# A change to a kernel

A Trainium2 kernel in raw Bass. Each change is traced through the code before it is run; then its result is given, and at the end why.

## The inputs

The reference program's inputs, by name, type and shape:

~~~text
L0_attn_x: float32 [2, 512, 256]
L0_attn_w_qkv: float32 [768, 256]
L0_attn_w_out: float32 [256, 256]
L0_ffn_Wg: float32 [16, 256]
L0_ffn_W1: float32 [16, 176, 256]
L0_ffn_W3: float32 [16, 176, 256]
L0_ffn_W2: float32 [16, 256, 176]
L0_ffn_Ws1: float32 [352, 256]
L0_ffn_Ws3: float32 [352, 256]
L0_ffn_Ws2: float32 [256, 352]
L0_c: float32 [2, 256]
L0_wmod: float32 [256, 1536]
L1_attn_Wq: float32 [256, 256]
L1_attn_bq: float32 [256]
L1_attn_Wk: float32 [16, 256]
L1_attn_bk: float32 [16]
L1_attn_Wv: float32 [16, 256]
L1_attn_bv: float32 [16]
L1_attn_Wo: float32 [256, 256]
L1_attn_bo: float32 [256]
L1_ffn_w12: float32 [8, 256, 256]
L1_ffn_w3: float32 [8, 256, 128]
L1_ffn_router_w: float32 [8, 256]
L1_ffn_expert_bias: float32 [8]
L1_ffn_sw1: float32 [1024, 256]
L1_ffn_sw2: float32 [1024, 256]
L1_ffn_sw3: float32 [256, 1024]
L1_c: float32 [2, 256]
L1_wmod: float32 [256, 1536]
~~~

## The kernel

This version passes the check below. Parts that the changes do not touch are left out, as marked.

~~~python
from contextlib import ExitStack
import numpy as np
import concourse.bass as bass
from concourse import mybir
F32 = mybir.dt.float32
F32R = mybir.dt.float32r
BF16 = mybir.dt.bfloat16
I32 = mybir.dt.int32
ACT = mybir.ActivationFunctionType
ALU = mybir.AluOpType
X = mybir.AxisListType.X
P = 128
B, S, D = 2, 512, 256
KC = D // P
NT = S // P
H, DH = 16, 16
UNITS = B * H
WIN = 64
KEYS0 = P + WIN
NEG = -2.0 ** 100
EPS = 1e-5
SCALE = DH ** -0.5
VW = 2 * DH
# ... lines 24 to 31 left out
SLOTS = 4
QUADS = UNITS // SLOTS
BQ = QUADS // B
WIDTH1 = [2 * P, 2 * P, 3 * P, 4 * P]
BANK1 = [(0, 0), (0, 2 * P), (1, 0), (2, 0)]
ORDER1 = [0, 1, 3, 2]
SPAN1 = sum((NT - kb) * P for kb in range(NT))
START1 = {kb: sum((NT - j) * P for j in ORDER1[:i]) for i, kb in enumerate(ORDER1)}
O_BANK = [[6, 7], [6, 6]]
Y0_BANK = [[4, 5], [7, 7]]
XT_BANK = [[(4, 5), (6, 7)], [(4, 5), (2, 3)], [(6, 7), (6, 7)], [(7, 0), (2, 3)]]
SPAN0 = NT * KEYS0
EXPERTS = [16, 8]
INTER = [176, 128]
SHARED = [352, 1024]
SHT = [-(-n // P) for n in SHARED]
TILES = [SHT[l] + EXPERTS[l] * INTER[l] // P for l in range(2)]
GR = 16
EG = P // GR
HALVES = [n // EG for n in EXPERTS]
TW = 2 * D + D
SELK = 32
TAIL = [3, 2]
EARLY = 3
EU = 2 * EARLY
CONSTS = 36
RSQRT_MAGIC = float(0x5F3759DF)
def build(nc, io, out):
    ctx = ExitStack()
    with ctx:
        def sb(name, shape, dt=F32):
            return ctx.enter_context(nc.sbuf_tensor(name, shape, dt))
        def sem(name):
            return ctx.enter_context(nc.semaphore(name))
        PS = ctx.enter_context(nc.psum_tensor("PS", [P, 8, 512], F32))
        q_scr = [nc.dram_tensor(f"q{l}_scr", [UNITS, ROWSM, S], F32, kind="Internal").ap() for l in range(2)]
        k0_scr = nc.dram_tensor("k0_scr", [UNITS, 2, DH, S], F32, kind="Internal").ap()
        k1_scr = nc.dram_tensor("k1_scr", [B, 2, DH, S], F32, kind="Internal").ap()
        x = sb("x", [P, B, NT, D])
        ident = sb("ident", [P, P])
        identB = sb("identB", [P, P], BF16)
# ... lines 73 to 80 stand in the diff
        tri = sb("tri", [P, 16, 16])
        ct = sb("ct", [P, 2, KC, B])
        sc = sb("sc", [P, 2, KC, B])
        wmod = [sb(f"wmod{l}", [P, KC, 6 * D]) for l in range(2)]
        modT = sb("modT", [P, 2, 8, B])
        gate = sb("gate", [P, 2, 2, B, D])
        w_raw = sb("w_raw", [P, KC, 3 * D])
        w_flat = w_raw[:, :, :].rearrange("p k n -> p (k n)").rearrange("p (c n) -> p c n", n=D)
        wqkv = [sb(f"wqkv_{n}", [P, KC, 3 * D], F32R) for n in ("hi", "lo")]
        wout = [[sb(f"wout{l}_{n}", [P, OC, D], F32R) for n in ("hi", "lo")] for l in range(2)]
        wq1 = [sb(f"wq1_{n}", [P, KC, D], F32R) for n in ("hi", "lo")]
        wkv1 = sb("wkv1", [P, KC, P + DH])
        wg = [sb(f"wg{l}", [P, KC, EXPERTS[l]]) for l in range(2)]
        bq = sb("bq", [P, KC])
        bqs = sb("bqs", [P, KC])
        bk = sb("bk", [P, 1])
        bv = sb("bv", [P, DH])
        bo = sb("bo", [P, D])
        ebias = sb("ebias", [P, EXPERTS[1]])
        stats = sb("stats", [P, B, NT, 6])
        mv = sb("mv", [P, B, NT, 2])
        ve = sb("ve", [P, B, NT])
        rs = sb("rs", [P, B, NT])
        nt_ = sb("nt", [P, B, NT])
        nm = sb("nm", [P, B, NT])
        xn = sb("xn", [P, NT, D])
        hF = sb("hF", [P, KC, B, S])
        wmodF = [w[:, :, :].rearrange("p k n -> p (k n)") for w in wmod]
        w_rawF = w_raw[:, :, :].rearrange("p k n -> p (k n)")
        hFF = hF[:, :, :, :].rearrange("p k b t -> p (k b t)")
        gsign = hFF[:, 0:2 * B * D]
        cmpA, cmpB = (w.rearrange("p (t a b) -> p t a b", a=16, b=16)
                      for w in (wmod[0][:, :, :].rearrange("p k n -> p (k n)")[:, 0:B * NT * 16 * 16],
                                hF[:, :, :, :].rearrange("p k b t -> p (k b t)")))
        hR = [sb(f"h_{n}", [P, KC, B, S], F32R) for n in ("hi", "lo")]
        qkR = [sb(f"qk_{n}", [P, 4, S], F32R) for n in ("hi", "lo")]
        q0F = hF[:, :, :, :].rearrange("p k b t -> p (k b) t")
        qF = w_raw[:, :, :].rearrange("p k n -> p (k n)").rearrange("p (m t) -> p m t", t=S)
        q1R = [qkR, [w[:, :, :].rearrange("p k n -> p (k n)").rearrange("p (m t) -> p m t", t=S) for w in wqkv]]
        qk = [sb(f"qk_slot{s}", [P, 2 * S + WIN], F32R) for s in range(SLOTS)]
        k1 = sb("k1", [P, B, S], F32R)
        q_masked = sb("q_masked", [P, SLOTS * S], F32R)
        qm = [q_masked[:, s * S:(s + 1) * S] for s in range(SLOTS)]
        V = sb("V", [P, NT, UNITS, DH])
        Vs = [sb(f"V_slot{s}", [P, NT, VW]) for s in range(2 * SLOTS)]
        V1 = sb("V1", [P, NT, B, VW])
        nmx = sb("nmx", [P, UNITS * NT])
        mxT = [sb(f"mxT_{n}", [H * NT, B, P], F32R) for n in ("hi", "lo")]
        pr = [sb(f"pr{s}", [P, SPAN1]) for s in range(2)]
        probs = [[pr[0], pr[1], w_rawF[:, 0:SPAN0], w_rawF[:, SPAN0:], *(wmodF[0][:, i * SPAN0:(i + 1) * SPAN0] for i in range(SLOTS))],
# ... lines 131 to 133 left out
        o_parts = sb("o_parts", [P, 3, S])
# ... lines 135 to 137 left out
        oT = [[w[:, :, :, :].rearrange("p k b t -> p (k b t)").rearrange("p (c t) -> p c t", t=S) for w in hR],
              [w[:, :, :] for w in qkR]]
        mask_raw = pr[1][:, 0:3 * KEYS0 + 3 * P]
# ... lines 141 to 152 left out
        cT = sb("cT", [SELK, B, S], F32R)
# ... lines 154 to 159 left out
        csel_raw = pr[1][0:SELK, 3 * KEYS0 + 3 * P:3 * KEYS0 + 5 * P]
        gact = [pr[b][:, 0:S] for b in range(B)]
        gu = [pr[b][:, S:2 * S] for b in range(B)]
        hid = [xn[:, 2 * b:2 * b + 2, :].rearrange("p t d -> p (t d)") for b in range(B)]
        hidR = [[qkR[a][:, b, :] for a in range(2)] for b in range(B)]
        in_names = ["ct", "wmod0a", "wmod0b", "wmod1", "x0", "x1", "wqkv", "ident", "mask", "csel", "tri", "headmask", "wout0", "wq1",
# ... lines 166 to 177 left out
        modT_taken = sem("modT_taken")
        gate_taken = sem("gate_taken")
        shifts1_taken = sem("shifts1_taken")
        stats_done = sem("stats_done")
        mv_done = sem("mv_done")
        rs_ready = sem("rs_ready")
        xn_ready = [sem(f"xn{b}_ready") for b in range(B)]
        xt_ready = sem("xt_ready")
        h_ready = [sem(f"h{b}_ready") for b in range(B)]
        hi_ready = sem("hi_ready")
        hl_ready = sem("hl_ready")
        proj = sem("proj")
        qhi = sem("qhi")
        qlo = sem("qlo")
        v_taken = sem("v_taken")
        v1_taken = sem("v1_taken")
        q0F_ready = sem("q0F_ready")
        qF_ready = sem("qF_ready")
        scr0_written = [sem(f"scr0_written{m}") for m in range(4)]
        scr1_written = sem("scr1_written")
        k1_loaded = sem("k1_loaded")
        y_ps = sem("y_ps")
        y_gated = sem("y_gated")
        x_new = sem("x_new")
        lg_ps = sem("lg_ps")
        z_ready = sem("z_ready")
        ez_ready = sem("ez_ready")
        cp_ready = sem("cp_ready")
        cT_ps = sem("cT_ps")
        cT_ready = sem("cT_ready")
        cB_ps = sem("cB_ps")
        cB_ready = sem("cB_ready")
        out_written = sem("out_written")
        at = []
# ... lines 212 to 218 stand in the diff
                "w0", "w1", "hi_w", "split", "g", "u", "silu", "gu", "hid", "hi", "lo", "w2",
                "early_hid", "early_lo")})
        ORDER0 = ((0, 1, 2, 3), (0, 2, 1, 3))
        LOOPS = [(TILES[l] - TAIL[l]) // 2 for l in range(2)]
        SPANS = [[(2, LOOPS[0])], [(2, SHT[1] // 2), (SHT[1] // 2, LOOPS[1])]]
        ORDER1Q = (2, 0, 1)
        BANKS1 = ((1, 6, 0, 4), (7, 6, 6, 7))
        PROJECTED1 = ((0, 2), (0, 3), (0, 0), (0, 1), (1, 2), (1, 0), (1, 1), (1, 3))
        def apart(l, i):
            return isinstance(i, int) and (2 <= i < 4 or i > TILES[l] - TAIL[l])
        def weights(l, i, s):
            return fwE[i % 2] if apart(l, i) else fwR[s]
        def tail(l):
            n, first = TAIL[l], TILES[l] - TAIL[l]
            return [(2 * first + k, k // n, first + k % n) for k in range(2 * n)]
        def routed(l, p, s):
            return 2 * p + s >= SHT[l]
        block = ctx.enter_context(nc.Block())
        def store_maxima(eng, l, b):
            for part, done in ((0, "mhi"), (1, "mlo")):
                eng.wait_ge(at[l][done], b + 1)
                eng.dma_start(q_scr[l][b * H:(b + 1) * H, ROWS + part, :].rearrange("u (t q) -> u t q", q=P),
                              mxT[part][:, b, :].bitcast(F32)).then_inc(at[l][f"mw{b}"], 16)
        @block.sync
        def _(sp):
            def load(name, dst, src):
                sp.dma_start(dst, src).then_inc(loaded[name], 16)
            load("ct", ct[:, :, :, :], io["ct"])
            for b in range(B):
                load(f"x{b}", x[:, b, :, :], io["x"][b * S:(b + 1) * S, :].rearrange("(t p) d -> p t d", p=P))
            w0 = io["wmod0"].rearrange("(k p) n -> p k n", p=P)
            load("wmod0a", wmod[0][:, :, 0:2 * D], w0[:, :, 0:2 * D])
            load("ident", ident[:, :], io["ident"])
            load("wqkv", w_raw[:, :, :], io["wqkv"].rearrange("k p n -> p k n"))
            load("wmod0b", wmod[0][:, :, 2 * D:], w0[:, :, 2 * D:])
            load("mask", mask_raw, io["mask"])
# ... lines 255 to 266 left out
            for n, (name, w) in enumerate((("wout0", OC), ("wq1", KC), ("wout1", OC))):
# ... lines 268 to 283 left out
            for b in range(B):
# ... lines 285 to 287 left out
                for i, m in enumerate(ORDER0[b]):
# ... lines 289 to 298 left out
            def load_keys_major(l, u):
                s = u % SLOTS
                if u >= SLOTS:
                    sp.wait_ge(at[l]["st"], u - 3)
                sp.dma_start(qk[s][0:ROWSM, 0:S].bitcast(F32), q_scr[l][u, :, :]).then_inc(at[l][f"qk{s}"], 16)
                if l == 0:
                    rows = k0_scr[u, :, :, :].rearrange("r d t -> (r d) t")
                    for half in range(2):
                        sp.dma_start(qk[s][half * ROWS // 2:(half + 1) * ROWS // 2, S + WIN:].bitcast(F32), rows)\
                            .then_inc(at[l][f"qk{s}"], 16)
            def load_attention(l):
                for b in range(B):
                    sp.wait_ge(at[l][f"mw{b}"], 16 * 2)
# ... lines 312 to 332 left out
            for b in range(B):
                for r in range(2):
                    sp.dma_start(k1[32 * r:32 * r + 32, b, :].bitcast(F32),
# ... lines 336 to 340 left out
            sp.wait_ge(at[0]["st"], UNITS)
            load_attention(1)
            load_ffn_rest(1)
            for b in range(B):
                for i in range(2):
                    sp.wait_ge(x_new, 2 * B * 3 + 2 * b + i + 1)
                    rows = slice(b * S + i * S // 2, b * S + (i + 1) * S // 2)
# ... lines 348 to 351 left out
        def _(pool):
# ... lines 353 to 357 left out
            for tile in [cparts[:, :, :, :], V1[:, :, :, :], zeroR[:, :].bitcast(F32), k1[:, :, :].bitcast(F32), zeroB[:, :]] \
                    + [t[:, :].bitcast(F32) for t in qk] + [t[:, :, :] for t in Vs]:
                nc.gpsimd.memset(tile, 0.0).then_inc(consts, 1)
            pool.wait_ge(loaded["ident"], 16)
            nc.gpsimd.tensor_copy(identB[:, :], ident[:, :]).then_inc(consts, 1)
            pool.wait_ge(loaded["mask"], 16)
            for to, (start, end) in ((0, (0, 2)), (2, (1, 3)), (4, (2, 5))):
                nc.gpsimd.tensor_copy(maskB[:, to * KEYS0:(to + end - start) * KEYS0],
                                      mask_raw[:, start * KEYS0:end * KEYS0]).then_inc(consts, 1)
            pool.wait_ge(loaded["csel"], 16)
            nc.gpsimd.tensor_copy(cselR[:, :, :].rearrange("p h q -> p (h q)"), csel_raw).then_inc(consts, 1)
            pool.wait_ge(consts, CONSTS - 14)
            for tile in [V1[:, :, :, DH:DH + 1]] + [t[:, :, DH:DH + 1] for t in Vs]:
                nc.gpsimd.memset(tile, 1.0).then_inc(consts, 1)
            for i, rows in enumerate([k1[ROWS:ROWSM, :, :]] + [t[ROWS:ROWSM, S + WIN:] for t in qk]):
                pool.wait_ge(consts, CONSTS - 5 + i)
                nc.gpsimd.memset(rows.bitcast(F32), 1.0).then_inc(consts, 1)
            pool.wait_ge(consts, CONSTS)
            for name, pair, raw in (("wout0", wout[0], w_flat[:, 0:OC, :]), ("wq1", wq1, w_flat[:, 0:KC, :]),
                                    ("wout1", wout[1], w_flat[:, 0:OC, :])):
                pool.wait_ge(loaded[name], 16)
                then(nc.gpsimd.tensor_copy(pair[0][:, :, :], raw))
                nc.gpsimd.tensor_tensor(pair[1][:, :, :], raw, pair[0][:, :, :].bitcast(F32), ALU.subtract)\
                    .then_inc(split, 1)
            def ge(s, value):
                if not (isinstance(value, int) and value <= 0):
                    pool.wait_ge(s, value)
            def take_values(g):
                if g >= 2:
                    pool.wait_ge(at[0]["o"], g - 1)
                for s in range(SLOTS):
                    nc.gpsimd.tensor_tensor(Vs[SLOTS * (g % 2) + s][:, :, 0:DH], V[:, :, SLOTS * g + s, :],
                                            zeroR[:, 0:NT * DH].bitcast(F32).rearrange("p (t d) -> p t d", d=DH), ALU.add)\
                        .then_inc(at[0]["vs"], 1)
            def out_low(l, g):
                pool.wait_ge(at[l]["oh"], g + 1)
                b, c = g // BQ, g % BQ
                nc.gpsimd.tensor_tensor(oT[b][1][:, c, :], oN, oT[b][0][:, c, :].bitcast(F32), ALU.subtract)\
                    .then_inc(at[l]["ol"], 1)
            def attention(l):
# ... lines 398 to 410 stand in the diff
                    pool.wait_ge(f[f"w{s}"], 16)
                    pool.wait_ge(f["hi_w"], i + 1)
                else:
                    pool.wait_ge(f["hi_w"], i + 1)
                w = weights(l, i, s)
                nc.gpsimd.tensor_tensor(w[1], fw[s][:, :], w[0].bitcast(F32), ALU.subtract)\
                    .then_inc(f["split"], 1)
            def early_unit(l, u, b):
                f = ff[l]
                pool.wait_ge(f["hi"], u + 1)
                nc.gpsimd.tensor_tensor(hidR[b][1], hid[b], hidR[b][0].bitcast(F32), ALU.subtract)\
                    .then_inc(f["early_lo"], 1)
            for l in range(2):
                attention(l)
                for u in range(EU):
                    early_unit(l, u, u % 2)
                    if u == EARLY - 1:
                        weights_low(l, EARLY, EARLY % 2)
                with pool.Fori(2, LOOPS[l]) as p:
                    for s in range(2):
                        weights_low(l, 2 * p + s, s)
                for i in range(2 * LOOPS[l], TILES[l]):
                    weights_low(l, i, i % 2)
        @block.tensor
        def _(pe):
            def ge(s, value):
                if not (isinstance(value, int) and value <= 0):
                    pe.wait_ge(s, value)
            PASSES = ((0, 0), (0, 1), (1, 0))
            def product(dst, left, right, chunks, **flags):
                n, total = 0, chunks * len(PASSES)
                for c in range(chunks):
                    for a, b in PASSES:
                        ins = nc.tensor.matmul(dst, left(a, c), right(b, c), start=n == 0, stop=n == total - 1)
                        n += 1
                return ins
            def shifts(l, j, bank):
                col = (0, 1, 3, 4)[j // 2] * D + (j % 2) * P
                for k in range(KC):
                    ins = nc.tensor.matmul(PS[:, bank, (l * 8 + j) * B:(l * 8 + j + 1) * B], wmod[l][:, k, col:col + P],
# ... lines 451 to 468 left out
            def gates(l, which=(0, 1)):
# ... lines 470 to 473 left out
                for g in which:
                    for b in range(B):
                        col = (2, 5)[g] * D
                        for k in range(KC):
                            ins = nc.tensor.matmul(PS[:, GATE_BANK[l][g], b * D:(b + 1) * D],
                                                   scb[:, k * B + b, :],
                                                   wmod[l][:, k, col:col + D], start=k == 0, stop=k == KC - 1)
                if 1 in which:
                    ins.then_inc(mod_ps, 1)
            def norm_transposes(n, batches=range(B)):
                for b in batches:
# ... lines 485 to 491 left out
                    if n == 3 and b == 0:
                        pe.wait_ge(at[1]["p"], UNITS - 1)
# ... lines 494 to 502 left out
            def project0(b, m):
# ... lines 504 to 510 left out
                bank = BANK0[b][m]
                if m < 4:
                    product(PS[:, bank, :], lambda a, c: wqkv[a][:, c, m * P:(m + 1) * P],
                            lambda a, c: hR[a][:, c, b, :], KC).then_inc(proj, 1)
                    return
                for j in range(2):
                    t = 2 * (m - 4) + j
                    ins = product(PS[:, bank, j * D:(j + 1) * D], lambda a, c: hR[a][:, c, b, t * P:(t + 1) * P],
                                  lambda a, c: wqkv[a][:, c, 2 * D:3 * D], KC)
                ins.then_inc(proj, 1)
            def project1(b, m):
# ... lines 522 to 529 left out
                elif b and m != 1:
                    pe.wait_ge(qF_ready, {2: 3, 0: 3, 3: 5}[m])
                elif b:
                    pe.wait_ge(qF_ready, 4)
                bank = BANKS1[b][m]
                if m < 2:
                    ins = product(PS[:, bank, :], lambda a, c: wq1[a][:, c, m * P:(m + 1) * P],
                                  lambda a, c: hR[a][:, c, b, :], KC)
                elif m == 2:
                    for c in range(KC):
                        ins = nc.tensor.matmul(PS[:, bank, :], wkv1[:, c, 0:P], hF[:, c, b, :],
                                               start=c == 0, stop=c == KC - 1)
                else:
                    for t in range(NT):
                        for c in range(KC):
                            ins = nc.tensor.matmul(PS[:, bank, t * DH:(t + 1) * DH], hF[:, c, b, t * P:(t + 1) * P],
                                                   wkv1[:, c, P:], start=c == 0, stop=c == KC - 1)
                ins.then_inc(proj, 1)
            def filler(count, bank):
                for _ in range(count):
                    nc.tensor.matmul(PS[:, bank, :], zeroB[:, :], maskB[:, 0:S], start=True, stop=True)
            def scores(l, g, s, b):
                a = at[l]
                u = 4 * g + s
                ge(a["qm"], u + 1)
                if l == 0:
                    k = qkR[0][:, bass.ds(2 + (g - BQ * b) // 2, 1), :].rearrange("p m t -> p (m t)")
                    for t in range(NT):
                        bank, col = 2 * (s % 2) + t // 2, (t % 2) * KEYS0
                        if t % 2 == 0:
                            ge(a["mxd"], 2 * (u - 2) + t // 2 + 1)
                            nc.tensor.matmul(PS[:, bank, 0:2 * KEYS0], identB[:, :], mask0[t // 2], start=True, stop=True)
                        before = WIN * (t > 0)
                        ins = nc.tensor.matmul(PS[:, bank, col + WIN - before:col + KEYS0], qm[s][:, t * P:(t + 1) * P],
                                               k[:, t * P - before:(t + 1) * P], start=False, stop=True,
                                               skip_group_check=True)
                        if t % 2:
                            ins.then_inc(a["s"], 1)
                    return
                ge(a["mxd"], 3 * (u - 1))
                first = 3 * (s % 2)
                def products(qt):
                    bank, col = BANK1[qt]
                    nc.tensor.matmul(PS[:, first + bank, col:col + WIDTH1[qt]], qm[s][:, qt * P:(qt + 1) * P],
                                     q1R[b][0][:, 2, 0:WIDTH1[qt]], start=col == 0, stop=True, skip_group_check=col > 0)
# ... lines 575 to 581 stand in the diff
                masked(1).then_inc(a["s"], 1)
                products(2)
                products(3)
                masked(2).then_inc(a["s"], 1)
                masked(3).then_inc(a["s"], 1)
            def max_rows(l, b):
                a = at[l]
                pe.wait_ge(a["mxd"], (2, 3)[l] * H * (b + 1))
                if b:
                    pe.wait_ge(a["mlo"], 1)
                nc.tensor.transpose(PS[0:H * NT, MAX_BANK[l], 0:P], nmx[:, b * H * NT:(b + 1) * H * NT], ident[:, :])\
                    .then_inc(a["mt"], 1)
            def local_maxima(beside):
                pe.wait_ge(consts, CONSTS)
                pe.wait_ge(qlo, 4)
                for b in range(B):
                    if b:
                        pe.wait_ge(v_taken, 2)
                        filler(8, 4)
                    pe.wait_ge(qhi, (4, 6)[b])
                    for s in range(SLOTS):
                        scores(0, BQ * b, s, b)
                        for work in beside[b][s]:
                            work()
                    if b:
                        max_rows(0, 0)
                        pe.wait_ge(qhi, 4 * B)
                    with pe.Fori(BQ * b + 1, BQ * (b + 1)) as g:
                        for s in range(SLOTS):
                            scores(0, g, s, b)
                max_rows(0, 1)
            def causal_maxima():
                later = {1: (0, 1), 3: (1, 2), 5: (1, 0), 7: (1, 1), 9: (1, 3)}
                project1(0, 2)
# ... lines 616 to 622 left out
                for i in range(H):
                    if i == 1:
                        pe.wait_ge(v1_taken, 1)
                    elif i == 8:
                        pe.wait_ge(qhi, 4 * B + 3)
                    scores(1, i // SLOTS, i % SLOTS, 0)
                    if i in later:
                        project1(*later[i])
                pe.wait_ge(qhi, 4 * B + 6)
                pe.wait_ge(v1_taken, 2)
                for s in range(SLOTS):
                    scores(1, BQ, s, 1)
                    if s % 2:
                        gates(1, (s // 2,))
                pe.wait_ge(gate_taken, 4)
                max_rows(1, 0)
                with pe.Fori(BQ + 1, 2 * BQ) as g:
                    for s in range(SLOTS):
                        scores(1, g, s, 1)
                filler(7, 7)
                max_rows(1, 1)
            def keys_major(l, u):
                a = at[l]
                s, b = u % SLOTS, u // H
                pe.wait_ge(a[f"qk{s}"], (48, 16)[l] * (u // SLOTS + 1))
                if u >= 2:
                    pe.wait_ge(a["p"], u - 1)
                if l == 0:
                    for kb in range(NT):
                        bank, col = 2 * (s % 2) + kb // 2, (kb % 2) * KEYS0
                        if kb % 2 == 0:
                            nc.tensor.matmul(PS[:, bank, 0:2 * KEYS0], identB[:, :], mask0T, start=True, stop=True)
                        ins = nc.tensor.matmul(PS[:, bank, col:col + KEYS0], qk[s][:, S + WIN + kb * P:S + WIN + (kb + 1) * P],
                                               qk[s][:, kb * P:kb * P + KEYS0], start=False, stop=True,
                                               skip_group_check=True)
                    ins.then_inc(a["st"], 1)
                    return
                first = 3 * (s % 2)
# ... lines 661 to 681 stand in the diff
                        if l == 0:
                            col, n = kb * KEYS0, min(KEYS0, S - kb * P)
                            v = Vs[slot][:, kb, :]
                        else:
                            col, n = START1[kb], S - kb * P
                            v = V1[:, kb, g // BQ, :]
                        ins = nc.tensor.matmul(PS[s * VW:(s + 1) * VW, O_BANK[l][g % 2], kb * P:kb * P + n], v,
                                               probs[l][slot][:, col:col + n],
                                               start=kb == 0, stop=kb == NT - 1, skip_group_check=True,
                                               tile_position=(0, s * VW))
                if blocks[-1] == NT - 1:
                    ins.then_inc(a["o"], 1)
            def project_out(l, b, chunks, first, tiles=range(NT)):
                for t in tiles:
                    bank = Y1_BANK + t // 2 if b else Y0_BANK[l][t // 2]
                    dst = PS[:, bank, (t % 2) * D:(t % 2 + 1) * D]
                    for c in chunks:
                        for i, (a, w) in enumerate(PASSES):
                            start = first and c == chunks[0] and i == 0
                            ins = nc.tensor.matmul(dst, oT[b][a][:, c, t * P:(t + 1) * P], wout[l][w][:, c, :],
                                                   start=start, stop=c == OC - 1 and i == len(PASSES) - 1,
                                                   skip_group_check=not first)
                    if t % 2 and chunks[-1] == OC - 1:
                        ins.then_inc(y_ps, 1)
            def values_pass(l):
                if l == 0:
                    shifts_rest0()
                    gates(0)
                else:
                    filler(10, 7)
                for s in range(2):
                    keys_major(l, s)
                pe.wait_ge(at[l]["mlo"], B)
                if l == 0:
                    pe.wait_ge(gate_taken, 2)
                for s in range(2, SLOTS):
                    keys_major(l, s)
                for g in range(1, QUADS):
                    keys_major(l, SLOTS * g)
                    keys_major(l, SLOTS * g + 1)
                    values(l, g - 1, (0,))
                    keys_major(l, SLOTS * g + 2)
# ... lines 724 to 727 left out
                    keys_major(l, SLOTS * g + 3)
                    if g == BQ + 1:
                        pe.wait_ge(split, (1, 3)[l])
                        pe.wait_ge(at[l]["ol"], BQ)
# ... lines 732 to 741 left out
            def out_projection(l):
                zero(Y1_BANK, Y1_BANK + 1)
                pe.wait_ge(at[l]["ol"], QUADS - 1)
                project_out(l, 1, range(OC - 1), False)
                pe.wait_ge(at[l]["ol"], QUADS)
                project_out(l, 1, range(OC - 1, OC), False)
            def logits(l, b):
                E = EXPERTS[l]
# ... lines 750 to 772 left out
            def zero(*banks):
                for bank in banks:
                    nc.tensor.matmul(PS[:, bank, :], zeroB[:, :], maskB[:, 0:S], start=True, stop=True)
            def ffn(l):
                f = ff[l]
                n = 2 * l + 1
                def down(u, b, w):
# ... lines 780 to 783 left out
                    for t in range(NT):
                        for i, (a, v) in enumerate(PASSES):
                            ins = nc.tensor.matmul(PS[:, 2 * b + t // 2, (t % 2) * D:(t % 2 + 1) * D],
                                                   hidR[u % 2 if isinstance(u, int) else b][a][:, t * P:(t + 1) * P],
                                                   w[v][:, 2 * D:], start=False, stop=True, skip_group_check=True)
                    ins.then_inc(f["w2"], 1)
                def up(u, b, w, tile, halves=(0, 1)):
                    ge(f["split"], tile + 1)
                    for i in halves:
                        if i == 0:
                            ge(f["silu"], u)
                        elif isinstance(u, int) and u <= EU:
# ... lines 796 to 867 left out
        def _(act):
# ... lines 869 to 905 left out
            def mask_q(l, b, g, s):
                a = at[l]
# ... lines 908 to 913 left out
            def mask_first(l, b):
                act.wait_ge(qhi, 4 * b + 2)
                act.wait_ge(loaded["headmask"], 16)
                for s in range(SLOTS):
                    mask_q(l, b, BQ * b, s)
            def mask_rest(l, b):
                with act.Fori(BQ * b + 1, BQ * (b + 1)) as g:
                    for s in range(SLOTS):
                        mask_q(l, b, g, s)
            def max_high(l, b):
                a = at[l]
# ... lines 925 to 946 left out
            act.wait_ge(at[0]["s"], 2 * H)
# ... lines 948 to 959 left out
            def exponentials(l, u):
                a = at[l]
                g, h, slot = u // SLOTS, u % 2, u % (2 * SLOTS)
                if g >= 2 and u % SLOTS == 0:
                    act.wait_ge(a["o"], g - 1)
                act.wait_ge(a["st"], u + 1)
                if l == 0:
                    nc.scalar.activation(
                        probs[l][slot][:, 0:SPAN0].rearrange("p (a k) -> p a k", k=2 * KEYS0),
                        PS[:, 2 * h:2 * h + 2, 0:2 * KEYS0], ACT.Exp)\
# ... lines 970 to 972 left out
                nc.scalar.activation(probs[l][slot][:, 0:SPAN1], flat[:, 0:SPAN1], ACT.Exp).then_inc(a["p"], 1)
            def attention(l):
# ... lines 975 to 977 left out
                for u in range(UNITS):
                    exponentials(l, u)
                    if u in (2 * SLOTS - 1, 3 * SLOTS - 1, 7 * SLOTS - 2):
                        i = u // SLOTS - 1 if u < 4 * SLOTS else 2
# ... lines 982 to 990 left out
            def weights_high(l, p, s):
# ... lines 992 to 998 left out
                elif isinstance(i, int) and i == 3:
                    act.wait_ge(y_ps, 4 * l + 4)
                elif isinstance(i, int) and i == 4:
                    act.wait_ge(f["w2"], EARLY + 1)
                elif not apart(l, i):
# ... lines 1004 to 1016 left out
            def ffn(l):
# ... lines 1018 to 1083 left out
                first = units[0][2]
                pair(LOOPS[l] - 1, True, None, first + 1)
                for u, b, i in units[:-1]:
                    unit(u, u % 2, True)
                    if u == units[0][0] and TAIL[l] > 2:
                        weights_high(l, (first + 2) // 2, (first + 2) % 2)
# ... lines 1090 to 1107 left out
            def take_q1(b, m):
# ... lines 1109 to 1112 left out
                bank = BANKS1[b][m]
                bias, scale = (bqs[:, m:m + 1], SCALE) if m < KC else (bk[:, :], 1.0)
                nc.scalar.activation(qF[:, m, :], PS[:, bank, :], ACT.Identity, bias=bias, scale=scale).then_inc(qF_ready, 1)
# ... lines 1116 to 1120 left out
            later = {5: (0, 1), 7: (1, 2), 9: (1, 0), 11: (1, 1)}
            for i in range(H):
                if i in (0, 8):
                    act.wait_ge(qhi, 4 * B + (2 if i == 0 else 3))
                mask_q(1, 0, i // SLOTS, i % SLOTS)
                if i == 1:
                    modulate(2, 1)
                elif i == 2:
                    h_high(2, 1)
                elif i in later:
                    take_q1(*later[i])
            act.wait_ge(qhi, 4 * B + 6)
            for s in range(SLOTS):
# ... lines 1134 to 1140 left out
        def _(dve):
# ... lines 1142 to 1151 left out
            def spread_silu(l):
                nc.vector.tensor_copy(scb[:, :, :], sc[:, l, :, :].rearrange("p k b -> p (k b)").unsqueeze(2)
                                      .to_broadcast([P, KC * B, P])).then_inc(scb_done, 1)
# ... lines 1155 to 1228 left out
            def maxima(l, g, s):
                a = at[l]
                u = 4 * g + s
                h = s % 2
                if l == 0:
                    for i in range(2):
                        ge(a["s"], 2 * u + i + 1)
                        nc.vector.tensor_reduce(nmx[:, bass.ds(NT * u + 2 * i, 2)],
                                                PS[:, 2 * h + i, 0:2 * KEYS0].rearrange("p (t k) -> p t k", k=KEYS0),
                                                X, ALU.max, negate=True).then_inc(a["mxd"], 1)
                    return
                for bank, qt, k, w in ((0, 0, 2, 2 * P), (1, 2, 1, 3 * P), (2, 3, 1, 4 * P)):
                    ge(a["s"], 3 * u + bank + 1)
                    nc.vector.tensor_reduce(nmx[:, bass.ds(NT * u + qt, k)],
                                            PS[:, 3 * h + bank, 0:k * w].rearrange("p (t k) -> p t k", k=w),
                                            X, ALU.max, negate=True).then_inc(a["mxd"], 1)
            def max_low(l, b):
                a = at[l]
# ... lines 1247 to 1249 left out
            def outputs(l, g):
                a = at[l]
                blocks = oF.rearrange("p (j c) -> p j c", c=VW)
# ... lines 1253 to 1255 left out
                nc.vector.reciprocal(rden[:, :], blocks[:, :, DH]).then_inc(a["rd"], 1)
                dve.wait_ge(a["rd"], g + 1)
                tt(blocks[:, :, 0:DH], blocks[:, :, 0:DH], rden[:, :].unsqueeze(2).to_broadcast([P, NT * VW // 8, DH]),
                   ALU.mult).then_inc(a["on"], 1)
                dve.wait_ge(a["on"], g + 1)
                ge(a["ol"], g)
                nc.vector.transpose(oN, oF).then_inc(a["od"], 1)
                dve.wait_ge(a["od"], g + 1)
                if l:
                    nc.vector.memset(oN[:, 0:1], 0.0).then_inc(a["oz"], 1)
                    dve.wait_ge(a["oz"], g + 1)
                nc.vector.tensor_copy(oT[g // BQ][0][:, g % BQ, :], oN).then_inc(a["oh"], 1)
            def maxima_first(l, b):
                for s in range(SLOTS):
                    maxima(l, BQ * b, s)
            def maxima_rest(l, b):
                with dve.Fori(BQ * b + 1, BQ * (b + 1)) as g:
                    for s in range(SLOTS):
# ... lines 1274 to 1280 left out
            for i, m in enumerate(ORDER0[1]):
# ... lines 1282 to 1292 left out
            def gate_and_add(l, which, b, i, bank):
                k = 2 * B * (2 * l + which) + 2 * b + i
                y = PS[:, bank, :].rearrange("p (t d) -> p t d", d=D)
                tmp = ytmp[1 - b if which else b][:, 2 * i:2 * i + 2, :]
                tt(tmp, y, gate[:, l, which, b, :].unsqueeze(1).to_broadcast([P, 2, D]), ALU.mult).then_inc(y_gated, 1)
# ... lines 1298 to 1304 left out
            def add_output_bias():
                dve.wait_ge(loaded["bo"], 16)
                gated_bias = ytmp[0][:, 0:B, :]
                then(tt(gated_bias, gate[:, 1, 0, :, :], bo[:, :].unsqueeze(1).to_broadcast([P, B, D]), ALU.mult))
                for b in range(B):
                    ins = tt(x[:, b, :, :], x[:, b, :, :], gated_bias[:, b, :].unsqueeze(1).to_broadcast([P, NT, D]), ALU.add)
                then(ins)
            def attention_outputs(l):
# ... lines 1313 to 1329 left out
                first = gate_and_add(l, 0, 1, 0, Y1_BANK)
                dve.wait_ge(y_ps, 4 * l + 4)
                last = gate_and_add(l, 0, 1, 1, Y1_BANK + 1)
                first()
# ... lines 1334 to 1345 left out
            def ranks(values, k, m, tril, chosen=None):
                A, Bv = cmpA[:, :, 0:m, 0:m], cmpB[:, :, 0:m, 0:m]
                shape = [P, B * NT, m, m]
                own = values.unsqueeze(3).to_broadcast(shape)
                other = values.unsqueeze(2).to_broadcast(shape)
                tt(A, other, own, ALU.is_gt)
                then(tt(Bv, other, own, ALU.is_equal))
                then(tt(Bv, Bv, tril[:, 0:m, 0:m].unsqueeze(1).to_broadcast(shape), ALU.mult))
# ... lines 1354 to 1364 left out
            def router0():
                E, G, T = EXPERTS[0], 4, B * NT
                dve.wait_ge(lg_ps, 1)
                raw = PS[:, LOGIT_BANK, 0:T * E].rearrange("p (t e) -> p t e", e=E)
                then(nc.vector.tensor_reduce(r4[0][:, :], raw, X, ALU.max))
                tt(lg[:, :, :], raw, r4[0][:, :].unsqueeze(2).to_broadcast([P, T, E]), ALU.subtract).then_inc(z_ready, 1)
# ... lines 1371 to 1373 left out
                then(tt(prob[:, :, :], ez[:, :, :], r4[1][:, :].unsqueeze(2).to_broadcast([P, T, E]), ALU.mult))
                then(nc.vector.tensor_reduce(gs[:, :, :], prob[:, :, :].rearrange("p t (g e) -> p t g e", e=E // G), X, ALU.max))
                ranks(gs[:, :, :], 2, G, tri, gs[:, :, :])
                spread = gs[:, :, :].rearrange("p t g -> p (t g)").unsqueeze(2).to_broadcast([P, T * G, E // G])
# ... lines 1378 to 1380 left out
                for t in range(T):
                    ins = nc.vector.max(top[:, t, :], masked[:, t, :])
                then(ins)
                for t in range(T):
# ... lines 1385 to 1389 left out
                shape = [P, T, E, 4]
                then(tt(hits, iota[:, :].unsqueeze(1).unsqueeze(3).to_broadcast(shape),
                        top[:, :, 0:4].unsqueeze(2).to_broadcast(shape), ALU.is_equal))
# ... lines 1393 to 1397 left out
            def router1():
                E, T = EXPERTS[1], B * NT
# ... lines 1400 to 1402 left out
                then(tt(masked[:, :, 0:E], s, ebias[:, :].unsqueeze(1).to_broadcast([P, T, E]), ALU.add))
# ... lines 1404 to 1409 left out
                then(tt(masked[:, :, 0:E], prob[:, :, 0:E], r4[0][:, :].unsqueeze(2).to_broadcast([P, T, E]), ALU.mult))
# ... lines 1411 to 1413 left out
            def ffn(l):
# ... lines 1415 to 1470 left out
                first = half_out(1, 0)
                last = half_out(1, 1)
                if l == 0:
                    first()
# ... lines 1475 to 1481 left out
            ffn(0)
            dve.wait_ge(loaded["bv"], 16)
            dve.wait_ge(consts, CONSTS)
            def q1_low(b, m):
                dve.wait_ge(qhi, 4 * B + 3 * b + ORDER1Q.index(m) + 1)
                tt(q1R[b][1][:, m, :], qF[:, m, :], q1R[b][0][:, m, :].bitcast(F32), ALU.subtract).then_inc(qlo, 1)
            def take_v1(b):
                dve.wait_ge(proj, 6 * B + PROJECTED1.index((b, 3)) + 1)
                tt(V1[:, :, b, 0:DH], PS[:, BANKS1[b][3], 0:NT * DH].rearrange("p (t d) -> p t d", d=DH),
                   bv[:, :].unsqueeze(1).to_broadcast([P, NT, DH]), ALU.add).then_inc(v1_taken, 1)
            q1_low(0, 2)
            take_v1(0)
            q1_low(0, 0)
            later = {2: lambda: h_low(2, 1), 6: lambda: q1_low(0, 1), 8: lambda: q1_low(1, 2), 10: lambda: q1_low(1, 0),
                     12: lambda: q1_low(1, 1), 13: lambda: take_v1(1)}
            for i in range(H):
                maxima(1, i // SLOTS, i % SLOTS)
                if i in later:
                    later[i]()
            maxima_first(1, 1)
            max_low(1, 0)
            maxima_rest(1, 1)
            max_low(1, 1)
            gate_steps(1)
            add_output_bias()
            attention_outputs(1)
            router1()
            ffn(1)
def shape_tables():
    q = np.arange(P)[:, None]
    c = np.arange(KEYS0)[None, :]
    band = (c >= q) & (c <= q + WIN)
    later = np.where(band, 0.0, NEG)
# ... lines 1515 to 1521 stand in the diff
    expert = np.arange(2)[None, :, None] * EG + np.arange(P)[None, None, :] // GR
    csel = ((k == expert) | (k == 16 + expert)).astype(np.float32).reshape(SELK, 2 * P)
    return {"ident": np.eye(P, dtype=np.float32), "mask": mask, "tri": np.ascontiguousarray(tri),
            "headmask": headmask, "csel": csel}
def chunked_T(w):
    return np.ascontiguousarray(w.T.reshape(KC, P, w.shape[0]))
def by_output_rows(w):
    w = np.pad(w.T.reshape(H, DH, D), ((0, 0), (0, VW - DH), (0, 0)))
    return np.ascontiguousarray(w.reshape(OC, P, D))
def ffn_tiles(l, routed, shared):
    tiles = []
    for r, sh in zip(routed, shared):
        sh = np.pad(sh, ((0, SHT[l] * P - sh.shape[0]), (0, 0)))
        r = r.reshape(HALVES[l], EG, INTER[l] // GR, GR, D).transpose(2, 0, 1, 3, 4).reshape(-1, D)
        tiles.append(np.concatenate([sh, r], 0).reshape(TILES[l], P, D))
    up = [w.transpose(0, 2, 1).reshape(TILES[l], KC, P, P).transpose(0, 2, 1, 3).reshape(TILES[l], P, D) for w in tiles[:2]]
    return np.ascontiguousarray(np.concatenate(up + [tiles[2]], 2))
def kernel(**inputs):
    import concourse.bacc as bacc
    from concourse.bass_utils import run_bass_kernel_spmd as run
    i = {k: np.asarray(v) for k, v in inputs.items()}
    tables = shape_tables()
    arrays = {
        "x": i["L0_attn_x"].reshape(B * S, D),
        "ct": np.ascontiguousarray(np.stack([i[f"L{l}_c"] for l in range(2)], 0).transpose(2, 0, 1)
                                   .reshape(KC, P, 2, B).transpose(1, 2, 0, 3)),
        "wmod0": i["L0_wmod"], "wmod1": i["L1_wmod"],
        "wqkv": chunked_T(i["L0_attn_w_qkv"]), "wout0": by_output_rows(i["L0_attn_w_out"]),
        "wq1": chunked_T(i["L1_attn_Wq"]),
        "wkv1": chunked_T(np.concatenate([np.tile(i["L1_attn_Wk"], (P // DH, 1)), i["L1_attn_Wv"]], 0)),
        "wout1": by_output_rows(i["L1_attn_Wo"]),
        "wg0": chunked_T(i["L0_ffn_Wg"]), "wg1": chunked_T(i["L1_ffn_router_w"]),
        "bq": np.ascontiguousarray(i["L1_attn_bq"].reshape(KC, P).T), "bk": np.tile(i["L1_attn_bk"], P // DH).reshape(P, 1),
        "bv": i["L1_attn_bv"], "bo": i["L1_attn_bo"], "ebias": i["L1_ffn_expert_bias"],
        "ffn0": ffn_tiles(0, [i["L0_ffn_W1"], i["L0_ffn_W3"], i["L0_ffn_W2"].transpose(0, 2, 1)],
                          [i["L0_ffn_Ws1"], i["L0_ffn_Ws3"], i["L0_ffn_Ws2"].T]),
        "ffn1": ffn_tiles(1, [i["L1_ffn_w12"][:, :INTER[1]], i["L1_ffn_w12"][:, INTER[1]:], i["L1_ffn_w3"].transpose(0, 2, 1)],
                          [i["L1_ffn_sw1"], i["L1_ffn_sw2"], i["L1_ffn_sw3"].T]),
    }
    arrays.update(tables)
    arrays = {k: np.ascontiguousarray(v) for k, v in arrays.items()}
    nc = bacc.Bacc("TRN2", target_bir_lowering=False, num_devices=1)
    io = {k: nc.dram_tensor(f"in_{k}", v.shape, F32, kind="ExternalInput").ap() for k, v in arrays.items()}
    out = nc.dram_tensor("out", (B * S, D), F32, kind="ExternalOutput").ap()
    build(nc, io, out)
    r = run(nc, [{f"in_{k}": v for k, v in arrays.items()}], core_ids=[0])
    return r.results[0]["out"].reshape(B, S, D)
~~~

## The check

Each version is built for the chip and then run in the instruction-level simulator with its race detector on. The run must end, and the outputs must be finite and agree with the reference within bounds. A version can fail by a data race, a semaphore race, a deadlock, NaN or inf, wrong values, a read of memory that it has not written, or a refusal by the build. The simulator fills memory that was never written with NaN and refuses most reads of bytes that still belong to an earlier tile.

## Change 1, to the kernel above

~~~diff
--- before.py
+++ after.py
@@ -73,8 +73,8 @@
         maskB = sb("maskB", [P, 5 * KEYS0 + 3 * P], BF16)
         mask0 = [maskB[:, 0:2 * KEYS0], maskB[:, KEYS0:3 * KEYS0]]
         mask0T = maskB[:, 3 * KEYS0:5 * KEYS0]
-        mask1 = maskB[:, 5 * KEYS0:5 * KEYS0 + 2 * P]
-        mask1T = maskB[:, 5 * KEYS0 + 2 * P:]
+        mask1 = maskB[:, 5 * KEYS0:5 * KEYS0 + P]
+        mask1_first = maskB[:, 5 * KEYS0 + P:]
         headmask = sb("headmask", [P, H])
         zeroR = sb("zeroR", [P, P], F32R)
         zeroB = sb("zeroB", [P, P], BF16)
@@ -212,7 +212,7 @@
         for l in range(2):
             at.append({n: sem(f"at{l}_{n}") for n in (
                 "qk0", "qk1", "qk2", "qk3", "qm", "s", "mxd", "mt", "mhi", "mlo", "mw0", "mw1", "st", "p", "vs", "o", "oe",
-                "rd", "on", "od", "oz", "oh", "ol")})
+                "rd", "on", "od", "oz", "oh", "ol", "sel")})
         ff = []
         for l in range(2):
             ff.append({n: sem(f"ff{l}_{n}") for n in (
@@ -398,13 +398,27 @@
                 if l == 0:
                     pool.wait_ge(v_taken, 2 * B)
                     take_values(0)
+                else:
+                    for u in range(SLOTS):
+                        clear_above(u)
                 for g in range(QUADS):
                     if l == 0 and g + 1 < QUADS:
                         take_values(g + 1)
+                    elif l:
+                        for u in range(SLOTS * (g + 1), min(SLOTS * (g + 2), UNITS)):
+                            clear_above(u)
                     out_low(l, g)
                     if g in (2, 3, QUADS - 2):
                         i = min(g - 2, 2)
                         weights_low(l, i, i % 2)
+            def clear_above(u):
+                pool.wait_ge(at[1]["p"], u + 1)
+                tile = probs[1][u % (2 * SLOTS)]
+                early = tile[:, 0:2 * S].rearrange("p (k q) -> p k q", q=S)[:, :, 0:P]
+                late = tile[:, 2 * S - P:2 * S + P].rearrange("p (k q) -> p k q", q=P)
+                nc.gpsimd.affine_select(early, early, [[-1, 2], [P - 1, P]], ALU.is_gt, 0.0, 1, -P)
+                ins = nc.gpsimd.affine_select(late, late, [[0, 2], [1, P]], ALU.is_gt, 0.0, 0, -1)
+                ins.then_inc(at[1]["sel"], 1)
             def weights_low(l, i, s):
                 f = ff[l]
                 if isinstance(i, int) and i < 2:
@@ -575,7 +589,7 @@
                 def masked(qt):
                     bank, col = BANK1[qt]
                     return nc.tensor.matmul(PS[:, first + bank, col + qt * P:col + WIDTH1[qt]], identB[:, :],
-                                            mask1[:, 0:WIDTH1[qt] - qt * P], start=False, stop=True, skip_group_check=True)
+                                            mask1 if qt else mask1_first, start=False, stop=True, skip_group_check=True)
                 products(0)
                 products(1)
                 masked(0)
@@ -661,21 +675,18 @@
                 for kb in (0, 1, 2, 3):
                     n = (NT - kb) * P
                     bank, col = first + START1[kb] // S, START1[kb] % S
-                    nc.tensor.matmul(PS[:, bank, col:col + n], k1[:, b, kb * P:(kb + 1) * P], qk[s][:, kb * P:S],
+                    ins = nc.tensor.matmul(PS[:, bank, col:col + n], k1[:, b, kb * P:(kb + 1) * P], qk[s][:, kb * P:S],
                                      start=col == 0, stop=True, skip_group_check=col > 0)
-                for bank in (0, 2):
-                    nc.tensor.matmul(PS[:, first + bank, 0:P], identB[:, :], mask1T, start=False, stop=True,
-                                     skip_group_check=True)
-                both = PS[:, first + 1, :].rearrange("p (k q) -> p k q", q=P)[:, 0:NT:NT - 1, :]
-                nc.tensor.matmul(both, identB[:, :], mask1T.unsqueeze(1).to_broadcast([P, 2, P]), start=False, stop=True,
-                                 skip_group_check=True).then_inc(a["st"], 1)
+                ins.then_inc(a["st"], 1)
             def values(l, g, blocks):
                 a = at[l]
                 if blocks[0] == 0:
                     ge(a["oe"], g - (1, 0)[l])
                     if l == 0:
                         pe.wait_ge(a["vs"], SLOTS * (g + 1))
-                    pe.wait_ge(a["p"], SLOTS * (g + 1))
+                        pe.wait_ge(a["p"], SLOTS * (g + 1))
+                    else:
+                        pe.wait_ge(a["sel"], SLOTS * (g + 1))
                 for kb in blocks:
                     for s in range(SLOTS):
                         slot = SLOTS * (g % 2) + s
@@ -1515,7 +1526,9 @@
     first = np.where(band & (c >= WIN), 0.0, NEG)
     causal = np.where(np.arange(P)[None, :] < q, 0.0, NEG)
     bandT = np.where((c >= q) & (c <= q + WIN), 0.0, NEG)
-    mask = np.concatenate([first, later, bandT, causal, np.full((P, P), NEG), causal.T], 1).astype(np.float32)
+    own = causal.copy()
+    own[0, 0] = 0.0
+    mask = np.concatenate([first, later, bandT, causal, own, np.full((P, P), NEG)], 1).astype(np.float32)
     headmask = (q // DH == np.arange(H)[None, :] % (P // DH)).astype(np.float32)
     tri = np.broadcast_to(np.tril(np.ones((16, 16)), -1), (P, 16, 16)).astype(np.float32)
     k = np.arange(SELK)[:, None, None]
~~~

### Trace

1. Hunks, in order.
 - `mask1` shrinks to P columns; `mask1T` becomes `mask1_first`, `maskB[:, 5*KEYS0+P:]`.
 - `at[l]` gains the semaphore `sel`.
 - Pool's `attention(1)` calls the new `clear_above(u)`, which edits `probs[1][u % 8]` in place with two `affine_select`s and increments `sel`.
 - `masked(qt)` takes `mask1_first` for qt 0 and `mask1` otherwise.
 - `keys_major` for l=1 drops its mask matmuls; `st` moves to the last product.
 - `values` for l=1 waits on `sel` instead of `p`.
 - The mask table becomes `causal, own, NEG` where it was `causal, NEG, causal.T`.

2. Mask widths. The table has 3*192 + 3*128 = 960 columns both before and after. The copy `(4, (2, 5))` moves raw columns 384..959 to maskB columns 768..1343, and maskB is 5*192+384 = 1344 wide. Columns 960..1087 are therefore causal, 1088..1215 own and 1216..1343 NEG. `mask1` is causal; `mask1_first` is own then NEG, 256 wide.

3. Does `masked` still match its output? qt 0 writes `col + 0 : col + 256`, 256 columns against 256. qt 1 has 256-128 = 128, qt 2 has 384-256 = 128 and qt 3 has 512-384 = 128, each against 128. The shapes agree, and key block 1 stays masked for query tile 0. `own[0, 0] = 0.0` makes query 0's maximum its score with key 0 instead of about -2^100.

4. Query 0 matters because the keys-major scores no longer carry NEG. A maximum of -2^100 there would make exp overflow; with own, query 0's exponent at key 0 is about 0.

5. Products in `keys_major`: START1 is {0:0, 1:512, 3:896, 2:1024}. Block 0 fills the first bank, block 1 columns 0..383 of the second, block 2 columns 0..255 of the third, and block 3 columns 384..511 of the second. Block 1 starts the second bank and block 3 follows with `start=False`. The Trainium skill's PSUM page states that `first_mm` clears the whole bank's bits and that a later matmul without it overwrites where the bit is clear, so block 3 overwrites. `st` sits on the kb=3 matmul, the last issued. MATMULs complete in program order, so the other three have landed.

6. Do the selects cover the diagonals? `early` takes columns 0..127 and 512..639: the diagonal tiles of blocks 0 and 1. `late` takes 896..1023 and 1024..1151: blocks 3 and 2. All four are covered, within SPAN1 = 1280, and the two views are disjoint.

7. The predicates, read as output, input, pattern, compare, fill, base, channel multiplier. Late: q - p > 0 keeps q > p, the strict causal rule with key p on partitions. Early: 1 - k + 127q - 128p > 0.
 - For k=0, p=q=0 gives 1, kept; p=q=1 gives 0, cleared; q=p+1 gives 128-p, kept for every p.
 - For k=1, p=q=0 gives 0, cleared; q=p+1 gives 127-p, and p is at most 126, so at least 1, kept.
 - For q < p the value is at most 1+127(p-1)-128p, negative.
 Only (0,0) of block 0 is an extra kept entry.

8. Can a denominator be zero? Query 0 keeps key 0 with exp near 1, so `reciprocal(rden)` sees about 1. `nc.vector.memset(oN[:, 0:1], 0.0)` still zeroes that token's output. Query 1 keeps key 0, its own maximum. No division by zero.

9. Could the unmasked exponentials reach inf? Future scores may exceed the causal maximum, and exp of a difference above about 88 overflows. Queries and keys come from normalised activations with SCALE = 0.25, so such a gap would need unusually large weights. A selected element is replaced by the fill instead of being multiplied by zero. The input magnitudes are not printed, so a small doubt remains.

10. Legality. The tiles are in SBUF, not PSUM, so GpSimd may access them. The operands are plain partition plus two free dimensions, matching patterns of sizes 2 and 128. The definition of `probs[1]` is left out; ACT writes `[:, 0:SPAN1]` of each tile, so the width suffices. The Trainium skill does not say anything about `affine_select` itself.

11. First accesses and completion. `pool.wait_ge(at[1]["p"], u + 1)` puts both selects after unit u's exponential. Only the second increments `sel`. Does that cover the first? The GPSIMD page of the Trainium skill has each Q7 core start the next instruction as soon as it finishes its share of the one before, with completion only after all eight cores' writes drain. Neither select reads what the other writes, and a finished second select implies a finished first on every core.

12. Reader: `values(1, g)` waits for sel >= 4(g+1). g=0 needs 4, after units 0..3; g=4 needs 20; g=7 needs 32. Each increment follows a wait on the matching `p`, so ACT's writes outside the diagonals are ordered too. `sel` has one incrementing engine, at one per unit.

13. Slot reuse. `exponentials` at u=8 waits for o >= 1, i.e. `values(0)` finished, which needed sel >= 4. The select of unit 0 is thereby before the overwrite by unit 8. At u=28, o >= 6 covers `values(5)`, hence units 20..23. This closes.

14. Does Pool's order deadlock? Pool clears units 0..3, then 4..7, then runs `out_low(1, 0)`. Unit 7's exponential needs `keys_major(7)`, issued after `values(0, (0,))`, which needs sel >= 4: already cleared. Middle trip g=3: clearing group 4 needs `keys_major(19)`, after `values(3, (0,))`, which needs sel >= 16 (cleared at g=2) and oe >= 3. `outputs(2)` needs ol >= 2 only before its transpose into `oN`, i.e. `out_low(1)`, done earlier. Last trip g=7 clears nothing, and sel has reached 32 at g=6.

15. Other waits: PE's `ol >= BQ` at g=5 needs `out_low(3)`, which Pool runs before clearing group 5. `weights_low` at g=2, 3, 6 follows ACT's slots at u=7, 11, 26, all earlier exponentials than those Pool has just waited for. `weights_high`'s waits are partly left out. `out_low(6)` follows the clear of group 7, and nothing printed for group 7's exponentials waits on it.

16. Removed wait on `p` in `values`: bank reuse in `keys_major` retains `p >= u-1`, and bank uses after `values(1, 7)` inherit p >= 32 through sel >= 32.

17. Weighing. The riskiest new access is the in-place edit of `probs[1]`, closed by `pool.wait_ge(at[1]["p"], u + 1)` before it and `pe.wait_ge(a["sel"], SLOTS * (g + 1))` after it. The zero denominator closes with own and the early predicate. What remains is overflow on unseen data and the builder's view of the select. The forecast is that the version passes.

Verdict before the run: it passes the check (chance of passing: 84 in 100).

### Result

The version passed the check. It also gave the right result on a Trainium2 chip.

## Why change 1 passed

A near version produced NaN or inf:

~~~text
NonfiniteError: dt.float32@PS_set:[[4096, 128], [1, 1280]]_acted has 128 nonfinite elements, 0.078125%
~~~

From that version to this one:

~~~diff
--- before.py
+++ after.py
@@ -74,6 +74,6 @@
         mask0 = [maskB[:, 0:2 * KEYS0], maskB[:, KEYS0:3 * KEYS0]]
         mask0T = maskB[:, 3 * KEYS0:5 * KEYS0]
-        mask1 = maskB[:, 5 * KEYS0:5 * KEYS0 + 2 * P]
-        mask1T = maskB[:, 5 * KEYS0 + 2 * P:]
+        mask1 = maskB[:, 5 * KEYS0:5 * KEYS0 + P]
+        mask1_first = maskB[:, 5 * KEYS0 + P:]
         headmask = sb("headmask", [P, H])
         zeroR = sb("zeroR", [P, P], F32R)
@@ -415,7 +415,8 @@
                 pool.wait_ge(at[1]["p"], u + 1)
                 tile = probs[1][u % (2 * SLOTS)]
-                for n, blocks in enumerate((tile[:, 0:2 * S].rearrange("p (k q) -> p k q", q=S)[:, :, 0:P],
-                                            tile[:, 2 * S - P:2 * S + P].rearrange("p (k q) -> p k q", q=P))):
-                    ins = nc.gpsimd.affine_select(blocks, blocks, [[0, 2], [1, P]], ALU.is_gt, 0.0, 0, -1)
+                early = tile[:, 0:2 * S].rearrange("p (k q) -> p k q", q=S)[:, :, 0:P]
+                late = tile[:, 2 * S - P:2 * S + P].rearrange("p (k q) -> p k q", q=P)
+                nc.gpsimd.affine_select(early, early, [[-1, 2], [P - 1, P]], ALU.is_gt, 0.0, 1, -P)
+                ins = nc.gpsimd.affine_select(late, late, [[0, 2], [1, P]], ALU.is_gt, 0.0, 0, -1)
                 ins.then_inc(at[1]["sel"], 1)
             def weights_low(l, i, s):
@@ -589,5 +590,5 @@
                     bank, col = BANK1[qt]
                     return nc.tensor.matmul(PS[:, first + bank, col + qt * P:col + WIDTH1[qt]], identB[:, :],
-                                            mask1[:, 0:WIDTH1[qt] - qt * P], start=False, stop=True, skip_group_check=True)
+                                            mask1 if qt else mask1_first, start=False, stop=True, skip_group_check=True)
                 products(0)
                 products(1)
@@ -1526,5 +1527,7 @@
     causal = np.where(np.arange(P)[None, :] < q, 0.0, NEG)
     bandT = np.where((c >= q) & (c <= q + WIN), 0.0, NEG)
-    mask = np.concatenate([first, later, bandT, causal, np.full((P, P), NEG), causal.T], 1).astype(np.float32)
+    own = causal.copy()
+    own[0, 0] = 0.0
+    mask = np.concatenate([first, later, bandT, causal, own, np.full((P, P), NEG)], 1).astype(np.float32)
     headmask = (q // DH == np.arange(H)[None, :] % (P // DH)).astype(np.float32)
     tri = np.broadcast_to(np.tril(np.ones((16, 16)), -1), (P, 16, 16)).astype(np.float32)
~~~

Dropping the keys-major mask matmuls means each exponential acts on unmasked scores minus the query's maximum, so every maximum must be a real score. Query 0 is the weak place: `causal` is strict, so its row 0 is NEG everywhere.

In the near version `masked(0)` added only NEG entries for query 0. Its maximum was therefore about -2^100, and the unmasked score plus about 2^100 overflowed in ACT's `ACT.Exp`. The message fits exactly. Query 0 occurs only in key block 0, one column over 128 key partitions, and 128 of 128 × 1280 elements is 0.078125%. The failure comes at the activation, before any select can clean it.

Here `own[0, 0] = 0.0`, read through `mask1_first` by `mask1 if qt else mask1_first`, lets key 0 set the maximum. The early select's `[[-1, 2], [P - 1, P]]` with base 1 and multiplier -P keeps that entry, so query 0's denominator is not zero. The message does not reach that second protection; a version with only the mask repaired is not run.

In the kernel before the change, `mask1T` put NEG into the keys-major scores too, so the large maximum cancelled. The rule comes from code and message: a maximum and the exponential it shifts must see compatible masks.

`sel` orders the in-place edit before `values`. The version also gave the right result on the chip.

The trace in hindsight. The forecast was right. Steps 3, 4 and 8 decided it: `own` gives query 0 a real maximum, and the early predicate keeps (0,0), so the denominator is positive. The near run confirms the overflow named in step 4. 

Recounted: START1 is 0, 512, 896 and 1024 for blocks 0, 1, 3 and 2; the early predicate at q=p+1 is 128-p-k; `sel` ends at 32.

Step 7 guessed the argument order of `affine_select`; the passing result agrees with it. Step 10 left the operation's legality and the `probs[1]` definition open, and step 15 the left-out waits of `weights_high`; for this kernel the passing run settles these. Step 9's doubt about overflow on future keys is settled only for the inputs run.

To carry over. When masking moves from before an exponential to after it, check each row that has no permitted key: its maximum must not be left at NEG, and its denominator must not be zero.
